# A change to a kernel

A Trainium2 kernel in raw Bass. Each change is traced through the code before it is run; then its result is given, and at the end why.

## The inputs

From the reference program:

~~~python
kernel_name = 'mk_adaln_ffn_d1_seqx_r8_42eab4'
~~~

The reference program's inputs, by name, type and shape:

~~~text
x: float32 [64, 32, 512]
cond_128: float32 [64, 128]
L0_cond_W0: float32 [128, 128]
L0_cond_b0: float32 [128]
L0_cond_W1: float32 [128, 128]
L0_cond_b1: float32 [128]
L0_cond_W2: float32 [128, 8]
L0_cond_b2: float32 [8]
L0_cond_weight: float32 [8, 32, 32, 1]
L0_cond_bias_k: float32 [8, 32]
L0_ffn_gate_w: float32 [512, 8]
L0_ffn_up_w: float32 [512, 1024]
L0_ffn_down_w: float32 [1024, 512]
L0_ffn_fc1_w: float32 [512, 256]
L0_ffn_fc2_w: float32 [256, 512]
L0_ffn_expert_w: float32 [256, 256]
L0_ffn_ln_gamma: float32 [512]
L0_ffn_ln_beta: float32 [512]
~~~

## The kernel

This version passes the check below. Parts that the changes do not touch are left out, as marked.

~~~python
import concourse.bass as bass
from concourse import mybir
from contextlib import ExitStack
def adaln_ffn_kernel(
    nc: bass.Bass,
    x: bass.AP,
    mlp: bass.AP,
    kernels: bass.AP,
    latents: bass.AP,
    experts: bass.AP,
    up_w: bass.AP,
    down_w: bass.AP,
    affine: bass.AP,
    out: bass.AP,
):
    fp32 = mybir.dt.float32
    f32r = mybir.dt.float32r
    ALU = mybir.AluOpType
    ACT = mybir.ActivationFunctionType
    AX = mybir.AxisListType
    NB, C, HID = x.shape
    D = mlp.shape[0]
    K = mlp.shape[1] - NB - 2 * D - 2
    SR = kernels.shape[0]
    FIRST, LAST = slice(0, K), slice(SR - K, SR)
    INT = up_w.shape[1]
    LAT = experts.shape[0]
    NE = latents.shape[1] - LAT
    P = 128
    G = P // C
    NT = NB // G
    TB = 4
    TOK = TB * P
    NBLK = NT // TB
    HC, IC, LC = HID // P, INT // P, LAT // P
    EPS = 1e-5
    ONE_BITS = 0x3F800000
    GC = 96
    WB = 4
    UPC = INT // 4
    DNC = IC // 4
    UP_BANK = [m % WB for m in range(IC)]
    LAT_BANK = [0, 1]
    GATE_BANK = 2
    MIX_BANK = [3, 0, 2, 3]
    MIX0_BANK = [7, 4, 7, 4]
    TOP_BANK = 1
    x_v = x.rearrange("(n g) c h -> (g c) n h", g=G)
    out_v = out.rearrange("(n g) c h -> (g c) n h", g=G)
    up_v = up_w.rearrange("(k p) n -> p k n", p=P)
    down_v = down_w.rearrange("(k p) n -> p k n", p=P)
    latents_v = latents.rearrange("(k p) n -> p k n", p=P)
    experts_v = experts.rearrange("(k p) n -> p k n", p=P)
    aggb_dram = nc.dram_tensor("aggb_dram", (NB * C,), fp32).ap()
    ctx = ExitStack()
    with ctx:
        def sb(name, shape, dt=fp32):
            return ctx.enter_context(nc.sbuf_tensor(name, shape, dt))
        def sem(name):
            return ctx.enter_context(nc.semaphore(name))
        up_hi = sb("up_hi", [P, HC, INT], f32r)
        up_lo = sb("up_lo", [P, HC, INT], f32r)
# ... lines 63 to 71 left out
        sq_hi = sb("sq_hi", [P, IC, TOK], f32r)
        sq_lo = sb("sq_lo", [P, IC, TOK], f32r)
# ... lines 74 to 77 left out
        relu_sq = sb("relu_sq", [P, 2, TOK])
        y_buf = sb("y_buf", [P, 2, HID])
        late = sb("late", [P, IC * HID])
        up_raw = late[:, :].rearrange("p (k n) -> p k n", k=HC)
# ... lines 82 to 90 left out
        agg = sb("agg", [P, NT, C])
        mix = sb("mix", [P, TB, P])
# ... lines 93 to 106 left out
        w2_sb = mlp_sb[:, NB + 2 * D:NB + 2 * D + K]
        b0_sb = mlp_sb[:, NB + 2 * D + K:NB + 2 * D + K + 1]
        b1_sb = mlp_sb[:, NB + 2 * D + K + 1:NB + 2 * D + K + 2]
        kernels_sb = sb("kernels_sb", [SR, kernels.shape[1]])
        weight_raw = kernels_sb[:, 0:C * C]
        bias_raw = kernels_sb[:, C * C:C * C + C]
        b2_sb = kernels_sb[0:1, C * C + C:C * C + C + K]
        hid1 = sb("hid1", [D, NB])
        hid2 = sb("hid2", [D, NB])
        att_exp = sb("att_exp", [NB, K])
        att = relu_sq[0:NB, 0, 0:SR]
        att_T = relu_sq[0:2 * K, 1, 0:NB]
        att_parts = sq_hi[0:SR, C * C // TOK, 0:NB]
        weight_parts = sq_hi[0:SR, 0:C * C // TOK, :].rearrange("k a n -> k (a n)")
        bias_parts = sq_lo[0:2 * K, 0, :]
        neg_max = sb("neg_max", [NB, 1])
        exp_sum = sb("exp_sum", [NB, 1])
        exp_inv = sb("exp_inv", [NB, 1])
        att_bias = y_buf[0:2 * K, 0, 0:TOK]
        aggb_rows = sb("aggb_rows", [NB, C])
        gate_sb = experts_sb[0:2 * NE, 0, 0:TOK]
        ident = sb("ident", [P, P])
        logits = sb("logits", [P, TB, NE])
        ones = sq_lo[0:2 * K, 1, 0:P]
        half = sb("half", [P, 1])
        warm = sb("warm", [P, 1])
        ps = ctx.enter_context(nc.psum_tensor("ps", [P, 8, TOK], fp32))
        H1 = ps[:, 4, 64:64 + NB]
        H2 = ps[:, 4, 128:128 + NB]
        LOGIT = ps[0:NB, 4, 192:192 + K]
        ATT_T = ps[0:SR, 4, 256:256 + NB]
        IDLE = ps[0:GC, 0, 0:2 * GC]
        AGG_B = ps[:, 1, :]
        AGGB_ROWS = ps[0:NB, 3, 0:C]
        TOP = ps[:, TOP_BANK, 0:TB * 2 * NE].rearrange("p (t s n) -> p t n s", t=TB, s=2)
        Q = [ps[:, 6, :], ps[:, 7, :]]
        AGG = ps[:, 5, :].rearrange("p (c b) -> p c b", b=NB)
        def agg_src(q, g, tiles):
            return AGG[q * C:(q + 1) * C, :, g:tiles * G:G]
        def agg_part(g, q):
            return agg[g * C:(g + 1) * C, :, q:C:G].rearrange("i n c -> i c n")
        def mix_part(g, q):
            return mix[g * C:(g + 1) * C, :, g * C + q:(g + 1) * C:G].rearrange("i t c -> i c t")
        def shared(t):
            return ps[:, 4 + t % 2, :]
        def routed(t):
            return ps[:, 6 + t % 2, :]
        def last_shared(half):
            return [shared(TB - 1), ps[:, LAT_BANK[0], :]][half][:, 0:HID // 2]
        mlp_loaded = sem("mlp_loaded")
        kernels_loaded = sem("kernels_loaded")
        experts_loaded = sem("experts_loaded")
        x_loaded = sem("x_loaded")
        up_loaded = [sem(f"up_loaded{i}") for i in range(4)]
        latents_loaded = sem("latents_loaded")
        down_loaded = [sem(f"down_loaded{i}") for i in range(4)]
        affine_loaded = sem("affine_loaded")
        stored = [sem(f"stored{t}") for t in range(TB)]
        zeroed = sem("zeroed")
        const_ready = sem("const_ready")
        dve_const = sem("dve_const")
        warmed = sem("warmed")
        h1_done = sem("h1_done")
        gelu_done = sem("gelu_done")
        h2_done = sem("h2_done")
        logit_done = sem("logit_done")
        max_done = sem("max_done")
        exp_done = sem("exp_done")
        inv_done = sem("inv_done")
        att_done = sem("att_done")
        attT_done = sem("attT_done")
        attT_copied = sem("attT_copied")
        att_hi_ready = sem("att_hi_ready")
        att_lo_ready = sem("att_lo_ready")
        weight_hi_ready = sem("weight_hi_ready")
        weight_lo_ready = sem("weight_lo_ready")
        attb_hi_ready = sem("attb_hi_ready")
        attb_lo_ready = sem("attb_lo_ready")
        agg_done = sem("agg_done")
        q_done = sem("q_done")
        q_hi_ready = sem("q_hi_ready")
        q_lo_ready = sem("q_lo_ready")
        attb_ready = sem("attb_ready")
        aggb_done = sem("aggb_done")
        aggb_copied = sem("aggb_copied")
        rows_done = sem("rows_done")
        rows_copied = sem("rows_copied")
        rows_stored = sem("rows_stored")
        aggb_loaded = sem("aggb_loaded")
        mix0_act = sem("mix0_act")
        mix0_dve = sem("mix0_dve")
        agg_act = sem("agg_act")
        agg_dve = sem("agg_dve")
        up_hi_ready = sem("up_hi_ready")
        up_lo_ready = sem("up_lo_ready")
        fc1_hi_ready = sem("fc1_hi_ready")
        fc1_lo_ready = sem("fc1_lo_ready")
        gate_hi_ready = sem("gate_hi_ready")
        gate_lo_ready = sem("gate_lo_ready")
# ... lines 206 to 209 left out
        h_ready = sem("h_ready")
# ... lines 211 to 236 left out
        def wait_past(eng, semaphore, value):
            if not (isinstance(value, int) and value == 0):
                eng.wait_ge(semaphore, value)
        block = ctx.enter_context(nc.Block())
        @block.sync
        def _(sp):
            sp.dma_start(mlp_sb[:, :], mlp).then_inc(mlp_loaded, 16)
            sp.dma_start(kernels_sb[:, :], kernels).then_inc(kernels_loaded, 16)
            sp.dma_start(experts_sb[:, :, :], experts_v).then_inc(experts_loaded, 16)
            sp.dma_start(x_cur[:, :, :], x_v[:, 0:TB, :]).then_inc(x_loaded, 16)
            for i in range(4):
                sp.dma_start(up_raw[:, :, i * UPC:(i + 1) * UPC],
                             up_v[:, :, i * UPC:(i + 1) * UPC]).then_inc(up_loaded[i], 16)
            sp.wait_ge(rows_copied, 1)
            sp.dma_start(aggb_dram.rearrange("(b o) -> b o", o=C), aggb_rows[:, :]).then_inc(rows_stored, 16)
            sp.dma_start(latents_sb[:, :, :], latents_v).then_inc(latents_loaded, 16)
            sp.dma_start(affine_sb[:, :, :], affine.partition_broadcast(P)).then_inc(affine_loaded, 16)
            sp.wait_ge(rows_stored, 16)
            sp.dma_start(agg_b[:, TOK:], aggb_dram[TOK:].partition_broadcast(P)).then_inc(aggb_loaded, 16)
            sp.wait_ge(up_hi_ready, 4)
            sp.wait_ge(up_lo_ready, IC)
            for i in range(4):
                sp.dma_start(down_raw[:, i * DNC:(i + 1) * DNC, :],
                             down_v[:, i * DNC:(i + 1) * DNC, :]).then_inc(down_loaded[i], 16)
            def load_next_x(b):
                sp.wait_ge(mix_done, HC * (b + 1))
                sp.wait_ge(xbeta_ready, b + 1)
                sp.dma_start(x_cur[:, :, :], x_v[:, bass.ds((b + 1) * TB, TB), :]).then_inc(x_loaded, 16)
            def store_block(b, tiles=TB):
                for t in range(tiles):
                    sp.wait_ge(final_done, TB * b + t + 1)
                    sp.dma_start(out_v[:, bass.ds(b * TB + t, 1), :],
                                 out_buf[:, t:t + 1, :]).then_inc(stored[t], 16)
            with sp.Fori(0, NBLK - 1) as b:
                load_next_x(b)
                store_block(b)
            store_block(NBLK - 1, TB - 1)
            for half in (0, 1):
                cols = slice(half * HID // 2, (half + 1) * HID // 2)
                sp.wait_ge(final_done, NT + half)
                sp.dma_start(out_v[:, NT - 1:NT, cols], out_buf[:, TB - 1:TB, cols]).then_inc(stored[TB - 1], 16)
            for t in range(TB - 1):
                sp.wait_ge(stored[t], 16 * NBLK)
            sp.wait_ge(stored[TB - 1], 16 * (NBLK + 1))
        @block.gpsimd
        def _(pool):
# ... lines 283 to 285 left out
                                    base=0, pattern=[[-1, P]], channel_multiplier=1).then_inc(const_ready, 1)
            nc.gpsimd.memset(mix[:, :, :], 0.0).then_inc(const_ready, 1)
            nc.gpsimd.memset(half[:, :], -0.5).then_inc(const_ready, 1)
            pool.wait_ge(fc1_hi_ready, 1)
            nc.gpsimd.tensor_tensor(fc1_lo[:, :, :], fc1_raw, fc1_hi[:, :, :].bitcast(fp32),
                                    ALU.subtract).then_inc(fc1_lo_ready, 1)
            pool.wait_ge(gate_hi_ready, 1)
            nc.gpsimd.tensor_tensor(gate_hl[:, :, NE:2 * NE], gate_raw, gate_hl[:, :, 0:NE].bitcast(fp32),
                                    ALU.subtract).then_inc(gate_lo_ready, 1)
            pool.wait_ge(agg_act, 2 * G)
            pool.wait_ge(agg_dve, 2 * G)
            def next_mix(b):
                pool.wait_ge(mix_done, HC * (b + 1))
                pool.wait_ge(xbeta_ready, b + 1)
# ... lines 300 to 310 left out
            def inverse_deviations(b):
                for t in range(TB):
                    pool.wait_ge(mv_done, 2 * (TB * b + t + 1))
                    nc.gpsimd.tensor_tensor(rstd[:, :], mv[:, 1:2], half[:, :], ALU.pow).then_inc(rstd_done, 1)
# ... lines 315 to 326 left out
            inverse_deviations(NBLK - 1)
        @block.scalar
        def _(act):
            act.wait_ge(dve_const, 1)
            nc.scalar.activation(warm[:, :], warm[:, :], ACT.Gelu).then_inc(warmed, 1)
            act.wait_ge(mlp_loaded, 16)
            act.wait_ge(h1_done, 1)
# ... lines 334 to 339 left out
            act.wait_ge(max_done, 1)
            nc.scalar.activation(att_exp[:, :], LOGIT, ACT.Exp, bias=neg_max[:, :],
                                 accum_out=exp_sum[:, :]).then_inc(exp_done, 1)
            def split_up(i):
                cols = slice(i * UPC, (i + 1) * UPC)
                act.wait_ge(up_loaded[i], 16)
                nc.scalar.copy(up_hi[:, :, cols], up_raw[:, :, cols]).then_inc(up_hi_ready, 1)
            def q_high(lc):
                act.wait_ge(q_done, lc + 1)
                nc.scalar.copy(q_hi[:, lc, :], Q[lc]).then_inc(q_hi_ready, 1)
            def mix_high(b, chunks=range(HC)):
                for c in chunks:
                    act.wait_ge(h_ready, HC * b + c + 1)
                    nc.scalar.copy(h_hi[:, c, :], h_full[:, c % 2, :]).then_inc(h_hi_ready, 1)
            act.wait_ge(const_ready, 2)
            act.wait_ge(agg_done, 1)
            for q in (0, 1):
                for g in range(G):
                    nc.scalar.copy(mix_part(g, q), agg_src(q, g, TB)).then_inc(mix0_act, 1)
            split_up(0)
            act.wait_ge(aggb_done, 1)
            nc.scalar.copy(agg_b[:, 0:TOK], AGG_B).then_inc(aggb_copied, 1)
            act.wait_ge(rows_done, 1)
            nc.scalar.copy(aggb_rows[:, :], AGGB_ROWS).then_inc(rows_copied, 1)
            split_up(1)
            mix_high(0, [0])
            mix_high(0, [1, 2, 3])
            split_up(2)
            split_up(3)
            for q in (0, 1):
                for g in range(G):
                    nc.scalar.copy(agg_part(g, q), agg_src(q, g, NT)).then_inc(agg_act, 1)
            act.wait_ge(latents_loaded, 16)
            nc.scalar.copy(fc1_hi[:, :, :], fc1_raw).then_inc(fc1_hi_ready, 1)
            act.wait_ge(dve_const, 2)
# ... lines 375 to 417 left out
        def _(dve):
            nc.vector.memset(warm[:, :], 0.0).then_inc(dve_const, 1)
            nc.vector.memset(gate_hl[:, :, :].bitcast(mybir.dt.uint32), 0).then_inc(dve_const, 1)
            nc.vector.memset(ones[:, :].bitcast(mybir.dt.uint32), ONE_BITS).then_inc(dve_const, 1)
            dve.wait_ge(kernels_loaded, 16)
            nc.vector.tensor_copy(weight_parts, weight_raw).then_inc(weight_hi_ready, 1)
            dve.wait_ge(weight_hi_ready, 1)
            nc.vector.tensor_tensor(weight_parts[LAST, :], weight_raw[LAST, :], weight_parts[LAST, :].bitcast(fp32),
                                    ALU.subtract).then_inc(weight_lo_ready, 1)
            dve.wait_ge(logit_done, 1)
            nc.vector.tensor_reduce(neg_max[:, :], LOGIT, AX.X, ALU.max, negate=True).then_inc(max_done, 1)
            dve.wait_ge(exp_done, 1)
            nc.vector.reciprocal(exp_inv[:, :], exp_sum[:, :]).then_inc(inv_done, 1)
            dve.wait_ge(inv_done, 1)
            nc.vector.tensor_scalar(att.rearrange("b (g k) -> b g k", k=K),
                                    att_exp[:, :].unsqueeze(1).to_broadcast([NB, SR // K, K]),
                                    exp_inv[:, :], None, ALU.mult).then_inc(att_done, 1)
            dve.wait_ge(attT_done, 1)
            nc.vector.tensor_copy(att_parts[:, :], ATT_T).then_inc(att_hi_ready, 1)
            dve.wait_ge(att_hi_ready, 1)
            nc.vector.tensor_tensor(att_parts[FIRST, :], ATT_T[FIRST, :], att_parts[FIRST, :].bitcast(fp32),
                                    ALU.subtract).then_inc(att_lo_ready, 1)
            nc.vector.tensor_copy(att_T[:, :], ATT_T[0:2 * K, :]).then_inc(attT_copied, 1)
            dve.wait_ge(attT_copied, 1)
            nc.vector.tensor_tensor(
                att_bias.rearrange("k (b o) -> k b o", o=C),
                att_T[:, 0:TOK // C].unsqueeze(2).to_broadcast([2 * K, TOK // C, C]),
                bias_raw[0:2 * K, :].unsqueeze(1).to_broadcast([2 * K, TOK // C, C]),
                ALU.mult).then_inc(attb_ready, 1)
            dve.wait_ge(attb_ready, 1)
            nc.vector.tensor_copy(bias_parts, att_bias).then_inc(attb_hi_ready, 1)
            dve.wait_ge(attb_hi_ready, 1)
            nc.vector.tensor_tensor(bias_parts[FIRST, :], att_bias[FIRST, :], bias_parts[FIRST, :].bitcast(fp32),
                                    ALU.subtract).then_inc(attb_lo_ready, 1)
            def split_up(m, n=1):
                cols = slice(m * P, (m + n) * P)
                dve.wait_ge(up_hi_ready, (m + n - 1) * P // UPC + 1)
                nc.vector.tensor_tensor(up_lo[:, :, cols], up_raw[:, :, cols],
                                        up_hi[:, :, cols].bitcast(fp32), ALU.subtract).then_inc(up_lo_ready, n)
            def q_low(lc):
                dve.wait_ge(q_hi_ready, lc + 1)
                nc.vector.tensor_tensor(q_lo[:, lc, :], Q[lc], q_hi[:, lc, :].bitcast(fp32),
                                        ALU.subtract).then_inc(q_lo_ready, 1)
            def mix_bias(b, c):
                dve.wait_ge(mix_done, HC * b + c + 1)
                bank = MIX0_BANK[c] if isinstance(b, int) and b == 0 else MIX_BANK[c]
                wait_past(dve, h_hi_ready, HC * b + max(c - 1, 0))
                wait_past(dve, h_lo_ready, HC * b + max(c - 1, 0))
                nc.vector.tensor_tensor(h_full[:, c % 2, :], ps[:, bank, :],
                                        agg_b[:, bass.ds(b * TOK, TOK)], ALU.add).then_inc(h_ready, 1)
            def mix_low(b, c):
                dve.wait_ge(h_hi_ready, HC * b + c + 1)
                nc.vector.tensor_tensor(h_lo[:, c, :], h_full[:, c % 2, :], h_hi[:, c, :].bitcast(fp32),
                                        ALU.subtract).then_inc(h_lo_ready, 1)
            dve.wait_ge(const_ready, 2)
            dve.wait_ge(agg_done, 1)
            for q in (2, 3):
                for g in range(G):
                    nc.vector.tensor_copy(mix_part(g, q), agg_src(q, g, TB)).then_inc(mix0_dve, 1)
            split_up(0, 2)
            dve.wait_ge(aggb_copied, 1)
            mix_bias(0, 0)
            split_up(2)
            mix_low(0, 0)
            mix_bias(0, 1)
            split_up(3)
            mix_low(0, 1)
            mix_bias(0, 2)
            mix_low(0, 2)
            mix_bias(0, 3)
            mix_low(0, 3)
            split_up(4, 2)
            split_up(6, 2)
            for q in (2, 3):
                for g in range(G):
                    nc.vector.tensor_copy(agg_part(g, q), agg_src(q, g, NT)).then_inc(agg_dve, 1)
            def split_square(b, m):
                dve.wait_ge(square_done, IC * b + m + 1)
                nc.vector.tensor_copy(sq_hi[:, m, :], relu_sq[:, m % 2, :]).then_inc(sq_hi_ready, 1)
# ... lines 497 to 607 left out
        def _(pe):
            def stay_warm(n):
                for i in range(n):
                    nc.tensor.matmul(IDLE, gate_hl[:, 0, :], gate_hl[:, 1:3, :], start=True, stop=True)
            def fold_expert(lc, half, m):
                cols = slice(half * HID // 2, (half + 1) * HID // 2)
                return nc.tensor.matmul(Q[lc][:, cols], expert_T[:, m, lc * P:(lc + 1) * P],
                                        fc2_raw[:, m, cols], start=(m == 0), stop=(m == LC - 1))
            pe.wait_ge(dve_const, 3)
            stay_warm(11)
            pe.wait_ge(mlp_loaded, 16)
            nc.tensor.matmul(H1, w0_sb, cond_T, start=True, stop=True).then_inc(h1_done, 1)
            stay_warm(5)
            pe.wait_ge(gelu_done, 1)
            nc.tensor.matmul(H2, w1_sb, hid1[:, :], start=True, stop=True).then_inc(h2_done, 1)
            stay_warm(4)
            pe.wait_ge(kernels_loaded, 16)
            pe.wait_ge(gelu_done, 2)
            nc.tensor.matmul(LOGIT, hid2[:, :], w2_sb, start=True, stop=False)
            nc.tensor.matmul(LOGIT, ones[0:1, 0:NB].bitcast(fp32), b2_sb, start=False, stop=True).then_inc(logit_done, 1)
            stay_warm(1)
            pe.wait_ge(experts_loaded, 16)
            fold_expert(0, 0, 0)
            stay_warm(1)
            pe.wait_ge(const_ready, 1)
            pe.wait_ge(att_done, 1)
            nc.tensor.transpose(ATT_T, att[:, :], ident[0:NB, 0:NB]).then_inc(attT_done, 1)
            fold_expert(0, 0, 1)
            pe.wait_ge(weight_lo_ready, 1)
            pe.wait_ge(att_lo_ready, 1)
            for c in range(C // G):
                last = nc.tensor.matmul(AGG[:, c, :], weight_parts[:, c * P:(c + 1) * P], att_parts[:, :],
                                        start=True, stop=True)
            last.then_inc(agg_done, 1)
            pe.wait_ge(attT_copied, 1)
            nc.tensor.matmul(AGGB_ROWS, att_T[0:K, :], bias_raw[0:K, :], start=True, stop=True).then_inc(rows_done, 1)
            stay_warm(1)
            pe.wait_ge(attb_lo_ready, 1)
            nc.tensor.matmul(AGG_B, ones[:, :], bias_parts, start=True, stop=True).then_inc(aggb_done, 1)
            stay_warm(3)
            def mix_chunk(b, c, bank):
                for t in range(TB):
                    last = nc.tensor.matmul(ps[:, bank, t * P:(t + 1) * P],
                                            x_cur[:, t, c * P:(c + 1) * P], mix[:, t, :], start=True, stop=True)
                last.then_inc(mix_done, 1)
            pe.wait_ge(x_loaded, 16)
            pe.wait_ge(mix0_act, 2 * G)
            pe.wait_ge(mix0_dve, 2 * G)
            mix_chunk(0, 0, MIX0_BANK[0])
            mix_chunk(0, 1, MIX0_BANK[1])
            pe.wait_ge(h_ready, 1)
            mix_chunk(0, 2, MIX0_BANK[2])
            fold_expert(0, 1, 0)
            def three_products(dst, a_hi, a_lo, b_hi, b_lo, first, last):
                nc.tensor.matmul(dst, a_hi, b_hi, start=first, stop=False)
                nc.tensor.matmul(dst, a_hi, b_lo, start=False, stop=False)
                return nc.tensor.matmul(dst, a_lo, b_hi, start=False, stop=last)
            def up_chunk(m, c):
                cols = slice(m * P, (m + 1) * P)
                return three_products(ps[:, UP_BANK[m], :], up_hi[:, c, cols], up_lo[:, c, cols],
                                      h_hi[:, c, :], h_lo[:, c, :], c == 0, c == HC - 1)
            def up_first_block():
                for c in range(HC):
                    pe.wait_ge(h_hi_ready, c + 1)
                    pe.wait_ge(h_lo_ready, c + 1)
                    for m in range(WB):
                        if c == 0:
                            pe.wait_ge(up_lo_ready, m + 1)
                        if c == 0 and m == 3:
                            pe.wait_ge(rows_copied, 1)
                        last = up_chunk(m, c)
                        if c == HC - 1:
                            last.then_inc(up_done, 1)
                    if c == 0:
                        pe.wait_ge(h_ready, 2)
                        mix_chunk(0, 3, MIX0_BANK[3])
                fold_expert(0, 1, 1).then_inc(q_done, 1)
                pe.wait_ge(h_ready, 3)
                for half in (0, 1):
                    for m in range(LC):
                        last = fold_expert(1, half, m)
                last.then_inc(q_done, 1)
                for m in range(WB, IC):
                    pe.wait_ge(up_lo_ready, m + 1)
                    pe.wait_ge(relu_done, m - WB + 1)
                    for c in range(HC):
                        last = up_chunk(m, c)
# ... lines 695 to 723 left out
            def wait_for_logits(b):
                pe.wait_ge(lat_lo_ready, LC * b + 2)
                pe.wait_ge(gate_copied, b + 1)
            def logits_to_rows():
                for t in range(TB):
                    last = nc.tensor.transpose(ps[:, TOP_BANK, t * 2 * NE:(t + 1) * 2 * NE],
                                               gate_sb[:, t * P:(t + 1) * P], ident[0:2 * NE, 0:2 * NE])
                last.then_inc(logits_done, 1)
            def down_product(b, first_block=False, last_block=False):
                for t in range(TB):
# ... lines 734 to 742 left out
                    if last_block and t == 0:
                        wait_for_logits(b)
                        logits_to_rows()
                    if first_block and t == 1:
                        pe.wait_ge(agg_act, 2 * G)
                        pe.wait_ge(agg_dve, 2 * G)
                    if last_block and t == TB - 1:
                        for half in (0, 1):
                            cols = slice(half * HID // 2, (half + 1) * HID // 2)
# ... lines 752 to 792 left out
_OUTS = [((64, 32, 512), 'float32')]
def kernel(x, cond_128, L0_cond_W0, L0_cond_b0, L0_cond_W1, L0_cond_b1, L0_cond_W2, L0_cond_b2, L0_cond_weight,
# ... lines 795 to 822 left out
    for name, value in ins.items():
        v = _np.ascontiguousarray(value)
        arrays[f"in_{name}_dram"] = v
        args.append(nc.dram_tensor(f"in_{name}_dram", v.shape, _mybir.dt.from_np(v.dtype), kind="ExternalInput").ap())
    for i, (shape, dtype) in enumerate(_OUTS):
        dt = _mybir.dt.from_np(_np.dtype(dtype))
        args.append(nc.dram_tensor(f"out_{i}_dram", shape, dt, kind="ExternalOutput").ap())
# ... lines 830 to 834 left out
~~~

## The check

Each version is built for the chip and then run in the instruction-level simulator with its race detector on. The run must end, and the outputs must be finite and agree with the reference within bounds. A version can fail by a data race, a semaphore race, a deadlock, NaN or inf, wrong values, a read of memory that it has not written, or a refusal by the build. The simulator fills memory that was never written with NaN and refuses most reads of bytes that still belong to an earlier tile.

## Change 1, to the kernel above

~~~diff
--- before.py
+++ after.py
@@ -21,8 +21,7 @@
     NB, C, HID = x.shape
     D = mlp.shape[0]
     K = mlp.shape[1] - NB - 2 * D - 2
-    SR = kernels.shape[0]
-    FIRST, LAST = slice(0, K), slice(SR - K, SR)
+    KH = 4
     INT = up_w.shape[1]
     LAT = experts.shape[0]
     NE = latents.shape[1] - LAT
@@ -34,16 +33,15 @@
     NBLK = NT // TB
     HC, IC, LC = HID // P, INT // P, LAT // P
     EPS = 1e-5
-    ONE_BITS = 0x3F800000
     GC = 96
     WB = 4
-    UPC = INT // 4
+    UP_COLS = [(0, 1), (1, 1), (2, 2), (4, 2), (6, 2)]
     DNC = IC // 4
     UP_BANK = [m % WB for m in range(IC)]
     LAT_BANK = [0, 1]
     GATE_BANK = 2
     MIX_BANK = [3, 0, 2, 3]
-    MIX0_BANK = [7, 4, 7, 4]
+    MIX0_BANK = [5, 4, 5, 4]
     TOP_BANK = 1
     x_v = x.rearrange("(n g) c h -> (g c) n h", g=G)
     out_v = out.rearrange("(n g) c h -> (g c) n h", g=G)
@@ -51,6 +49,7 @@
     down_v = down_w.rearrange("(k p) n -> p k n", p=P)
     latents_v = latents.rearrange("(k p) n -> p k n", p=P)
     experts_v = experts.rearrange("(k p) n -> p k n", p=P)
+    weight_v = kernels[0:K, 0:C * C].rearrange("(a k) (o i) -> o a k i", k=KH, i=C)
     aggb_dram = nc.dram_tensor("aggb_dram", (NB * C,), fp32).ap()
     ctx = ExitStack()
     with ctx:
@@ -107,46 +106,47 @@
         w2_sb = mlp_sb[:, NB + 2 * D:NB + 2 * D + K]
         b0_sb = mlp_sb[:, NB + 2 * D + K:NB + 2 * D + K + 1]
         b1_sb = mlp_sb[:, NB + 2 * D + K + 1:NB + 2 * D + K + 2]
-        kernels_sb = sb("kernels_sb", [SR, kernels.shape[1]])
-        weight_raw = kernels_sb[:, 0:C * C]
-        bias_raw = kernels_sb[:, C * C:C * C + C]
-        b2_sb = kernels_sb[0:1, C * C + C:C * C + C + K]
+        weight_raw = sb("weight_raw", [P, K // KH, C])
+        weight_rep = sb("weight_rep", [P, K // KH, G, C])
+        weight_T = sb("weight_T", [P, C, K])
+        bias_sb = sb("bias_sb", [K, C + K])
+        bias_raw = bias_sb[:, 0:C]
+        b2_sb = bias_sb[0:1, C:C + K]
+        sel_g = sb("sel_g", [NB, G])
+        sel = sb("sel", [NB, G, C])
+        in_tile = sb("in_tile", [NB, NT])
+        att_tiles = sb("att_tiles", [NB, NT, K])
+        att_P = sb("att_P", [P, NT, K])
         hid1 = sb("hid1", [D, NB])
         hid2 = sb("hid2", [D, NB])
         att_exp = sb("att_exp", [NB, K])
-        att = relu_sq[0:NB, 0, 0:SR]
-        att_T = relu_sq[0:2 * K, 1, 0:NB]
-        att_parts = sq_hi[0:SR, C * C // TOK, 0:NB]
-        weight_parts = sq_hi[0:SR, 0:C * C // TOK, :].rearrange("k a n -> k (a n)")
-        bias_parts = sq_lo[0:2 * K, 0, :]
+        att = sb("att", [NB, K])
+        att_T = sb("att_T", [K, NB])
+        first_terms = relu_sq[:, :, :].rearrange("p a (t o k) -> p (a t) o k", o=C, k=K)
+        rest_terms = y_buf[:, :, :].rearrange("p a (t o k) -> p (a t) o k", o=C, k=K)
         neg_max = sb("neg_max", [NB, 1])
         exp_sum = sb("exp_sum", [NB, 1])
         exp_inv = sb("exp_inv", [NB, 1])
-        att_bias = y_buf[0:2 * K, 0, 0:TOK]
+        att_bias = y_buf[0:K, 0, 0:TOK]
         aggb_rows = sb("aggb_rows", [NB, C])
         gate_sb = experts_sb[0:2 * NE, 0, 0:TOK]
         ident = sb("ident", [P, P])
         logits = sb("logits", [P, TB, NE])
-        ones = sq_lo[0:2 * K, 1, 0:P]
+        ones = sb("ones", [K, P])
         half = sb("half", [P, 1])
         warm = sb("warm", [P, 1])
         ps = ctx.enter_context(nc.psum_tensor("ps", [P, 8, TOK], fp32))
         H1 = ps[:, 4, 64:64 + NB]
         H2 = ps[:, 4, 128:128 + NB]
         LOGIT = ps[0:NB, 4, 192:192 + K]
-        ATT_T = ps[0:SR, 4, 256:256 + NB]
+        ATT_T = ps[0:K, 4, 256:256 + NB]
+        ATT_P = ps[:, 4, 320:320 + NT * K].rearrange("p (t k) -> p t k", k=K)
+        WEIGHT_T = ps[:, 5, 0:K * C]
         IDLE = ps[0:GC, 0, 0:2 * GC]
         AGG_B = ps[:, 1, :]
         AGGB_ROWS = ps[0:NB, 3, 0:C]
         TOP = ps[:, TOP_BANK, 0:TB * 2 * NE].rearrange("p (t s n) -> p t n s", t=TB, s=2)
         Q = [ps[:, 6, :], ps[:, 7, :]]
-        AGG = ps[:, 5, :].rearrange("p (c b) -> p c b", b=NB)
-        def agg_src(q, g, tiles):
-            return AGG[q * C:(q + 1) * C, :, g:tiles * G:G]
-        def agg_part(g, q):
-            return agg[g * C:(g + 1) * C, :, q:C:G].rearrange("i n c -> i c n")
-        def mix_part(g, q):
-            return mix[g * C:(g + 1) * C, :, g * C + q:(g + 1) * C:G].rearrange("i t c -> i c t")
         def shared(t):
             return ps[:, 4 + t % 2, :]
         def routed(t):
@@ -154,10 +154,11 @@
         def last_shared(half):
             return [shared(TB - 1), ps[:, LAT_BANK[0], :]][half][:, 0:HID // 2]
         mlp_loaded = sem("mlp_loaded")
-        kernels_loaded = sem("kernels_loaded")
+        weight_loaded = sem("weight_loaded")
+        bias_loaded = sem("bias_loaded")
         experts_loaded = sem("experts_loaded")
         x_loaded = sem("x_loaded")
-        up_loaded = [sem(f"up_loaded{i}") for i in range(4)]
+        up_loaded = [sem(f"up_loaded{i}") for i in range(len(UP_COLS))]
         latents_loaded = sem("latents_loaded")
         down_loaded = [sem(f"down_loaded{i}") for i in range(4)]
         affine_loaded = sem("affine_loaded")
@@ -176,13 +177,18 @@
         att_done = sem("att_done")
         attT_done = sem("attT_done")
         attT_copied = sem("attT_copied")
-        att_hi_ready = sem("att_hi_ready")
-        att_lo_ready = sem("att_lo_ready")
-        weight_hi_ready = sem("weight_hi_ready")
-        weight_lo_ready = sem("weight_lo_ready")
-        attb_hi_ready = sem("attb_hi_ready")
-        attb_lo_ready = sem("attb_lo_ready")
-        agg_done = sem("agg_done")
+        sel_g_ready = sem("sel_g_ready")
+        sel_ready = sem("sel_ready")
+        weight_rep_ready = sem("weight_rep_ready")
+        weightT_done = sem("weightT_done")
+        weightT_copied = sem("weightT_copied")
+        att_tiles_ready = sem("att_tiles_ready")
+        attP_done = sem("attP_done")
+        attP_copied = sem("attP_copied")
+        first_terms_ready = sem("first_terms_ready")
+        first_agg_ready = sem("first_agg_ready")
+        rest_terms_ready = sem("rest_terms_ready")
+        rest_agg_ready = sem("rest_agg_ready")
         q_done = sem("q_done")
         q_hi_ready = sem("q_hi_ready")
         q_lo_ready = sem("q_lo_ready")
@@ -195,10 +201,9 @@
         aggb_loaded = sem("aggb_loaded")
         mix0_act = sem("mix0_act")
         mix0_dve = sem("mix0_dve")
-        agg_act = sem("agg_act")
-        agg_dve = sem("agg_dve")
         up_hi_ready = sem("up_hi_ready")
         up_lo_ready = sem("up_lo_ready")
+        up_lo_pool = sem("up_lo_pool")
         fc1_hi_ready = sem("fc1_hi_ready")
         fc1_lo_ready = sem("fc1_lo_ready")
         gate_hi_ready = sem("gate_hi_ready")
@@ -241,20 +246,21 @@
         @block.sync
         def _(sp):
             sp.dma_start(mlp_sb[:, :], mlp).then_inc(mlp_loaded, 16)
-            sp.dma_start(kernels_sb[:, :], kernels).then_inc(kernels_loaded, 16)
+            sp.dma_start(bias_sb[:, :], kernels[0:K, C * C:]).then_inc(bias_loaded, 16)
             sp.dma_start(experts_sb[:, :, :], experts_v).then_inc(experts_loaded, 16)
             sp.dma_start(x_cur[:, :, :], x_v[:, 0:TB, :]).then_inc(x_loaded, 16)
-            for i in range(4):
-                sp.dma_start(up_raw[:, :, i * UPC:(i + 1) * UPC],
-                             up_v[:, :, i * UPC:(i + 1) * UPC]).then_inc(up_loaded[i], 16)
+            for i, (m, n) in enumerate(UP_COLS):
+                cols = slice(m * P, (m + n) * P)
+                sp.dma_start(up_raw[:, :, cols], up_v[:, :, cols]).then_inc(up_loaded[i], 16)
             sp.wait_ge(rows_copied, 1)
             sp.dma_start(aggb_dram.rearrange("(b o) -> b o", o=C), aggb_rows[:, :]).then_inc(rows_stored, 16)
             sp.dma_start(latents_sb[:, :, :], latents_v).then_inc(latents_loaded, 16)
             sp.dma_start(affine_sb[:, :, :], affine.partition_broadcast(P)).then_inc(affine_loaded, 16)
             sp.wait_ge(rows_stored, 16)
             sp.dma_start(agg_b[:, TOK:], aggb_dram[TOK:].partition_broadcast(P)).then_inc(aggb_loaded, 16)
-            sp.wait_ge(up_hi_ready, 4)
-            sp.wait_ge(up_lo_ready, IC)
+            sp.wait_ge(up_hi_ready, IC)
+            sp.wait_ge(up_lo_ready, 5)
+            sp.wait_ge(up_lo_pool, 3)
             for i in range(4):
                 sp.dma_start(down_raw[:, i * DNC:(i + 1) * DNC, :],
                              down_v[:, i * DNC:(i + 1) * DNC, :]).then_inc(down_loaded[i], 16)
@@ -286,14 +292,45 @@
                                     base=0, pattern=[[-1, P]], channel_multiplier=1).then_inc(const_ready, 1)
             nc.gpsimd.memset(mix[:, :, :], 0.0).then_inc(const_ready, 1)
             nc.gpsimd.memset(half[:, :], -0.5).then_inc(const_ready, 1)
+            pool.wait_ge(bias_loaded, 16)
+            pool.wait_ge(attT_copied, 1)
+            nc.gpsimd.tensor_tensor(
+                att_bias.rearrange("k (b o) -> k b o", o=C),
+                att_T[:, 0:TOK // C].unsqueeze(2).to_broadcast([K, TOK // C, C]),
+                bias_raw.unsqueeze(1).to_broadcast([K, TOK // C, C]),
+                ALU.mult).then_inc(attb_ready, 1)
+            for m in (0, 1, 3):
+                cols = slice(m * P, (m + 1) * P)
+                pool.wait_ge(up_hi_ready, [1, 2, 4, 4][m])
+                nc.gpsimd.tensor_tensor(up_lo[:, :, cols], up_raw[:, :, cols], up_hi[:, :, cols].bitcast(fp32),
+                                        ALU.subtract).then_inc(up_lo_pool, 1)
+            pool.wait_ge(weightT_copied, 1)
+            pool.wait_ge(attP_copied, 1)
+            pool.wait_ge(aggb_done, 1)
+            for j in range(1, NBLK):
+                if j > 1:
+                    pool.wait_ge(rest_agg_ready, j - 1)
+                nc.gpsimd.tensor_tensor(
+                    rest_terms,
+                    weight_T[:, :, :].unsqueeze(1).to_broadcast([P, TB, C, K]),
+                    att_P[:, j * TB:(j + 1) * TB, :].unsqueeze(2).to_broadcast([P, TB, C, K]),
+                    ALU.mult).then_inc(rest_terms_ready, 1)
+                pool.wait_ge(rest_terms_ready, 3 * j - 2)
+                nc.gpsimd.tensor_tensor(rest_terms[:, :, :, 0:4], rest_terms[:, :, :, 0:4], rest_terms[:, :, :, 4:8],
+                                        ALU.add).then_inc(rest_terms_ready, 1)
+                pool.wait_ge(rest_terms_ready, 3 * j - 1)
+                nc.gpsimd.tensor_tensor(rest_terms[:, :, :, 0:2], rest_terms[:, :, :, 0:2], rest_terms[:, :, :, 2:4],
+                                        ALU.add).then_inc(rest_terms_ready, 1)
+                pool.wait_ge(rest_terms_ready, 3 * j)
+                nc.gpsimd.tensor_tensor(agg[:, j * TB:(j + 1) * TB, :], rest_terms[:, :, :, 0],
+                                        rest_terms[:, :, :, 1], ALU.add).then_inc(rest_agg_ready, 1)
             pool.wait_ge(fc1_hi_ready, 1)
             nc.gpsimd.tensor_tensor(fc1_lo[:, :, :], fc1_raw, fc1_hi[:, :, :].bitcast(fp32),
                                     ALU.subtract).then_inc(fc1_lo_ready, 1)
             pool.wait_ge(gate_hi_ready, 1)
             nc.gpsimd.tensor_tensor(gate_hl[:, :, NE:2 * NE], gate_raw, gate_hl[:, :, 0:NE].bitcast(fp32),
                                     ALU.subtract).then_inc(gate_lo_ready, 1)
-            pool.wait_ge(agg_act, 2 * G)
-            pool.wait_ge(agg_dve, 2 * G)
+            pool.wait_ge(rest_agg_ready, NBLK - 1)
             def next_mix(b):
                 pool.wait_ge(mix_done, HC * (b + 1))
                 pool.wait_ge(xbeta_ready, b + 1)
@@ -327,6 +364,8 @@
             inverse_deviations(NBLK - 1)
         @block.scalar
         def _(act):
+            for k in range(KH):
+                act.dma_start(weight_raw[k * C:(k + 1) * C, :, :], weight_v[:, :, k, :]).then_inc(weight_loaded, 16)
             act.wait_ge(dve_const, 1)
             nc.scalar.activation(warm[:, :], warm[:, :], ACT.Gelu).then_inc(warmed, 1)
             act.wait_ge(mlp_loaded, 16)
@@ -340,10 +379,19 @@
             act.wait_ge(max_done, 1)
             nc.scalar.activation(att_exp[:, :], LOGIT, ACT.Exp, bias=neg_max[:, :],
                                  accum_out=exp_sum[:, :]).then_inc(exp_done, 1)
+            act.wait_ge(inv_done, 1)
+            nc.scalar.mul(att[:, :], att_exp[:, :], exp_inv[:, 0:1]).then_inc(att_done, 1)
+            act.wait_ge(attT_done, 1)
+            nc.scalar.copy(att_T[:, :], ATT_T).then_inc(attT_copied, 1)
+            act.wait_ge(attP_done, 1)
+            nc.scalar.copy(att_P[:, :, :], ATT_P).then_inc(attP_copied, 1)
+            act.wait_ge(rows_done, 1)
+            nc.scalar.copy(aggb_rows[:, :], AGGB_ROWS).then_inc(rows_copied, 1)
             def split_up(i):
-                cols = slice(i * UPC, (i + 1) * UPC)
+                m, n = UP_COLS[i]
+                cols = slice(m * P, (m + n) * P)
                 act.wait_ge(up_loaded[i], 16)
-                nc.scalar.copy(up_hi[:, :, cols], up_raw[:, :, cols]).then_inc(up_hi_ready, 1)
+                nc.scalar.copy(up_hi[:, :, cols], up_raw[:, :, cols]).then_inc(up_hi_ready, n)
             def q_high(lc):
                 act.wait_ge(q_done, lc + 1)
                 nc.scalar.copy(q_hi[:, lc, :], Q[lc]).then_inc(q_hi_ready, 1)
@@ -352,23 +400,19 @@
                     act.wait_ge(h_ready, HC * b + c + 1)
                     nc.scalar.copy(h_hi[:, c, :], h_full[:, c % 2, :]).then_inc(h_hi_ready, 1)
             act.wait_ge(const_ready, 2)
-            act.wait_ge(agg_done, 1)
-            for q in (0, 1):
-                for g in range(G):
-                    nc.scalar.copy(mix_part(g, q), agg_src(q, g, TB)).then_inc(mix0_act, 1)
-            split_up(0)
+            act.wait_ge(first_agg_ready, 1)
+            for g in (0, 1):
+                r = slice(g * C, (g + 1) * C)
+                nc.scalar.copy(mix[r, :, r], agg[r, 0:TB, :]).then_inc(mix0_act, 1)
             act.wait_ge(aggb_done, 1)
             nc.scalar.copy(agg_b[:, 0:TOK], AGG_B).then_inc(aggb_copied, 1)
-            act.wait_ge(rows_done, 1)
-            nc.scalar.copy(aggb_rows[:, :], AGGB_ROWS).then_inc(rows_copied, 1)
+            split_up(0)
             split_up(1)
             mix_high(0, [0])
+            split_up(2)
             mix_high(0, [1, 2, 3])
-            split_up(2)
             split_up(3)
-            for q in (0, 1):
-                for g in range(G):
-                    nc.scalar.copy(agg_part(g, q), agg_src(q, g, NT)).then_inc(agg_act, 1)
+            split_up(4)
             act.wait_ge(latents_loaded, 16)
             nc.scalar.copy(fc1_hi[:, :, :], fc1_raw).then_inc(fc1_hi_ready, 1)
             act.wait_ge(dve_const, 2)
@@ -418,40 +462,41 @@
         def _(dve):
             nc.vector.memset(warm[:, :], 0.0).then_inc(dve_const, 1)
             nc.vector.memset(gate_hl[:, :, :].bitcast(mybir.dt.uint32), 0).then_inc(dve_const, 1)
-            nc.vector.memset(ones[:, :].bitcast(mybir.dt.uint32), ONE_BITS).then_inc(dve_const, 1)
-            dve.wait_ge(kernels_loaded, 16)
-            nc.vector.tensor_copy(weight_parts, weight_raw).then_inc(weight_hi_ready, 1)
-            dve.wait_ge(weight_hi_ready, 1)
-            nc.vector.tensor_tensor(weight_parts[LAST, :], weight_raw[LAST, :], weight_parts[LAST, :].bitcast(fp32),
-                                    ALU.subtract).then_inc(weight_lo_ready, 1)
+            nc.vector.memset(ones[:, :], 1.0).then_inc(dve_const, 1)
+            dve.wait_ge(const_ready, 1)
+            nc.vector.tensor_reduce(sel_g[:, :], ident[0:NB, 0:NB].rearrange("b (t g) -> b g t", g=G), AX.X,
+                                    ALU.add).then_inc(sel_g_ready, 1)
+            nc.vector.tensor_reduce(in_tile[:, :], ident[0:NB, 0:NB].rearrange("b (t g) -> b t g", g=G), AX.X,
+                                    ALU.add).then_inc(sel_g_ready, 1)
+            dve.wait_ge(sel_g_ready, 1)
+            nc.vector.tensor_copy(sel[:, :, :], sel_g[:, :].unsqueeze(2).to_broadcast([NB, G, C])).then_inc(sel_ready, 1)
+            dve.wait_ge(weight_loaded, 16 * KH)
+            nc.vector.tensor_copy(weight_rep[:, :, :, :],
+                                  weight_raw[:, :, :].unsqueeze(2).to_broadcast([P, K // KH, G, C])
+                                  ).then_inc(weight_rep_ready, 1)
+            dve.wait_ge(weightT_done, 1)
+            nc.vector.tensor_copy(weight_T[:, :, :], WEIGHT_T.rearrange("p (k o) -> p o k", o=C)
+                                  ).then_inc(weightT_copied, 1)
             dve.wait_ge(logit_done, 1)
             nc.vector.tensor_reduce(neg_max[:, :], LOGIT, AX.X, ALU.max, negate=True).then_inc(max_done, 1)
             dve.wait_ge(exp_done, 1)
             nc.vector.reciprocal(exp_inv[:, :], exp_sum[:, :]).then_inc(inv_done, 1)
             dve.wait_ge(inv_done, 1)
-            nc.vector.tensor_scalar(att.rearrange("b (g k) -> b g k", k=K),
-                                    att_exp[:, :].unsqueeze(1).to_broadcast([NB, SR // K, K]),
-                                    exp_inv[:, :], None, ALU.mult).then_inc(att_done, 1)
-            dve.wait_ge(attT_done, 1)
-            nc.vector.tensor_copy(att_parts[:, :], ATT_T).then_inc(att_hi_ready, 1)
-            dve.wait_ge(att_hi_ready, 1)
-            nc.vector.tensor_tensor(att_parts[FIRST, :], ATT_T[FIRST, :], att_parts[FIRST, :].bitcast(fp32),
-                                    ALU.subtract).then_inc(att_lo_ready, 1)
-            nc.vector.tensor_copy(att_T[:, :], ATT_T[0:2 * K, :]).then_inc(attT_copied, 1)
-            dve.wait_ge(attT_copied, 1)
+            dve.wait_ge(sel_g_ready, 2)
+            nc.vector.scalar_tensor_tensor(
+                out=att_tiles[:, :, :], in0=att_exp[:, :].unsqueeze(1).to_broadcast([NB, NT, K]),
+                scalar=exp_inv[:, 0:1], in1=in_tile[:, :].unsqueeze(2).to_broadcast([NB, NT, K]),
+                op0=ALU.mult, op1=ALU.mult).then_inc(att_tiles_ready, 1)
+            dve.wait_ge(weightT_copied, 1)
+            dve.wait_ge(attP_done, 1)
             nc.vector.tensor_tensor(
-                att_bias.rearrange("k (b o) -> k b o", o=C),
-                att_T[:, 0:TOK // C].unsqueeze(2).to_broadcast([2 * K, TOK // C, C]),
-                bias_raw[0:2 * K, :].unsqueeze(1).to_broadcast([2 * K, TOK // C, C]),
-                ALU.mult).then_inc(attb_ready, 1)
-            dve.wait_ge(attb_ready, 1)
-            nc.vector.tensor_copy(bias_parts, att_bias).then_inc(attb_hi_ready, 1)
-            dve.wait_ge(attb_hi_ready, 1)
-            nc.vector.tensor_tensor(bias_parts[FIRST, :], att_bias[FIRST, :], bias_parts[FIRST, :].bitcast(fp32),
-                                    ALU.subtract).then_inc(attb_lo_ready, 1)
+                first_terms, weight_T[:, :, :].unsqueeze(1).to_broadcast([P, TB, C, K]),
+                ATT_P[:, 0:TB, :].unsqueeze(2).to_broadcast([P, TB, C, K]), ALU.mult).then_inc(first_terms_ready, 1)
+            dve.wait_ge(first_terms_ready, 1)
+            nc.vector.tensor_reduce(agg[:, 0:TB, :], first_terms, AX.X, ALU.add).then_inc(first_agg_ready, 1)
             def split_up(m, n=1):
                 cols = slice(m * P, (m + n) * P)
-                dve.wait_ge(up_hi_ready, (m + n - 1) * P // UPC + 1)
+                dve.wait_ge(up_hi_ready, m + n)
                 nc.vector.tensor_tensor(up_lo[:, :, cols], up_raw[:, :, cols],
                                         up_hi[:, :, cols].bitcast(fp32), ALU.subtract).then_inc(up_lo_ready, n)
             def q_low(lc):
@@ -470,17 +515,15 @@
                 nc.vector.tensor_tensor(h_lo[:, c, :], h_full[:, c % 2, :], h_hi[:, c, :].bitcast(fp32),
                                         ALU.subtract).then_inc(h_lo_ready, 1)
             dve.wait_ge(const_ready, 2)
-            dve.wait_ge(agg_done, 1)
-            for q in (2, 3):
-                for g in range(G):
-                    nc.vector.tensor_copy(mix_part(g, q), agg_src(q, g, TB)).then_inc(mix0_dve, 1)
-            split_up(0, 2)
+            dve.wait_ge(first_agg_ready, 1)
+            for g in (2, 3):
+                r = slice(g * C, (g + 1) * C)
+                nc.vector.tensor_copy(mix[r, :, r], agg[r, 0:TB, :]).then_inc(mix0_dve, 1)
             dve.wait_ge(aggb_copied, 1)
             mix_bias(0, 0)
-            split_up(2)
             mix_low(0, 0)
             mix_bias(0, 1)
-            split_up(3)
+            split_up(2)
             mix_low(0, 1)
             mix_bias(0, 2)
             mix_low(0, 2)
@@ -488,9 +531,6 @@
             mix_low(0, 3)
             split_up(4, 2)
             split_up(6, 2)
-            for q in (2, 3):
-                for g in range(G):
-                    nc.vector.tensor_copy(agg_part(g, q), agg_src(q, g, NT)).then_inc(agg_dve, 1)
             def split_square(b, m):
                 dve.wait_ge(square_done, IC * b + m + 1)
                 nc.vector.tensor_copy(sq_hi[:, m, :], relu_sq[:, m % 2, :]).then_inc(sq_hi_ready, 1)
@@ -614,50 +654,51 @@
                 return nc.tensor.matmul(Q[lc][:, cols], expert_T[:, m, lc * P:(lc + 1) * P],
                                         fc2_raw[:, m, cols], start=(m == 0), stop=(m == LC - 1))
             pe.wait_ge(dve_const, 3)
-            stay_warm(11)
+            stay_warm(10)
             pe.wait_ge(mlp_loaded, 16)
             nc.tensor.matmul(H1, w0_sb, cond_T, start=True, stop=True).then_inc(h1_done, 1)
-            stay_warm(5)
+            stay_warm(2)
             pe.wait_ge(gelu_done, 1)
             nc.tensor.matmul(H2, w1_sb, hid1[:, :], start=True, stop=True).then_inc(h2_done, 1)
-            stay_warm(4)
-            pe.wait_ge(kernels_loaded, 16)
+            pe.wait_ge(const_ready, 1)
+            pe.wait_ge(weight_rep_ready, 1)
+            for a in range(K // KH):
+                last = nc.tensor.transpose(WEIGHT_T[:, a * P:(a + 1) * P],
+                                           weight_rep[:, a, :, :].rearrange("p g i -> p (g i)"), ident[:, :])
+            last.then_inc(weightT_done, 1)
+            pe.wait_ge(bias_loaded, 16)
+            nc.tensor.matmul(LOGIT, ones[0:1, 0:NB], b2_sb, start=True, stop=False)
             pe.wait_ge(gelu_done, 2)
-            nc.tensor.matmul(LOGIT, hid2[:, :], w2_sb, start=True, stop=False)
-            nc.tensor.matmul(LOGIT, ones[0:1, 0:NB].bitcast(fp32), b2_sb, start=False, stop=True).then_inc(logit_done, 1)
-            stay_warm(1)
+            nc.tensor.matmul(LOGIT, hid2[:, :], w2_sb, start=False, stop=True).then_inc(logit_done, 1)
+            stay_warm(2)
             pe.wait_ge(experts_loaded, 16)
             fold_expert(0, 0, 0)
-            stay_warm(1)
-            pe.wait_ge(const_ready, 1)
+            pe.wait_ge(sel_ready, 1)
+            pe.wait_ge(att_tiles_ready, 1)
+            nc.tensor.matmul(ATT_P.rearrange("p t k -> p (t k)"), sel[:, :, :].rearrange("b g i -> b (g i)"),
+                             att_tiles[:, :, :].rearrange("b t k -> b (t k)"),
+                             start=True, stop=True).then_inc(attP_done, 1)
             pe.wait_ge(att_done, 1)
             nc.tensor.transpose(ATT_T, att[:, :], ident[0:NB, 0:NB]).then_inc(attT_done, 1)
             fold_expert(0, 0, 1)
-            pe.wait_ge(weight_lo_ready, 1)
-            pe.wait_ge(att_lo_ready, 1)
-            for c in range(C // G):
-                last = nc.tensor.matmul(AGG[:, c, :], weight_parts[:, c * P:(c + 1) * P], att_parts[:, :],
-                                        start=True, stop=True)
-            last.then_inc(agg_done, 1)
             pe.wait_ge(attT_copied, 1)
-            nc.tensor.matmul(AGGB_ROWS, att_T[0:K, :], bias_raw[0:K, :], start=True, stop=True).then_inc(rows_done, 1)
-            stay_warm(1)
-            pe.wait_ge(attb_lo_ready, 1)
-            nc.tensor.matmul(AGG_B, ones[:, :], bias_parts, start=True, stop=True).then_inc(aggb_done, 1)
-            stay_warm(3)
+            nc.tensor.matmul(AGGB_ROWS, att_T[:, :], bias_raw, start=True, stop=True).then_inc(rows_done, 1)
+            fold_expert(0, 1, 0)
+            fold_expert(0, 1, 1).then_inc(q_done, 1)
+            pe.wait_ge(attb_ready, 1)
+            nc.tensor.matmul(AGG_B, ones[:, :], att_bias, start=True, stop=True).then_inc(aggb_done, 1)
             def mix_chunk(b, c, bank):
                 for t in range(TB):
                     last = nc.tensor.matmul(ps[:, bank, t * P:(t + 1) * P],
                                             x_cur[:, t, c * P:(c + 1) * P], mix[:, t, :], start=True, stop=True)
                 last.then_inc(mix_done, 1)
             pe.wait_ge(x_loaded, 16)
-            pe.wait_ge(mix0_act, 2 * G)
-            pe.wait_ge(mix0_dve, 2 * G)
+            pe.wait_ge(mix0_act, 2)
+            pe.wait_ge(mix0_dve, 2)
             mix_chunk(0, 0, MIX0_BANK[0])
             mix_chunk(0, 1, MIX0_BANK[1])
             pe.wait_ge(h_ready, 1)
             mix_chunk(0, 2, MIX0_BANK[2])
-            fold_expert(0, 1, 0)
             def three_products(dst, a_hi, a_lo, b_hi, b_lo, first, last):
                 nc.tensor.matmul(dst, a_hi, b_hi, start=first, stop=False)
                 nc.tensor.matmul(dst, a_hi, b_lo, start=False, stop=False)
@@ -671,8 +712,10 @@
                     pe.wait_ge(h_hi_ready, c + 1)
                     pe.wait_ge(h_lo_ready, c + 1)
                     for m in range(WB):
-                        if c == 0:
-                            pe.wait_ge(up_lo_ready, m + 1)
+                        if c == 0 and m == 2:
+                            pe.wait_ge(up_lo_ready, 1)
+                        elif c == 0:
+                            pe.wait_ge(up_lo_pool, [1, 2, 2, 3][m])
                         if c == 0 and m == 3:
                             pe.wait_ge(rows_copied, 1)
                         last = up_chunk(m, c)
@@ -681,14 +724,12 @@
                     if c == 0:
                         pe.wait_ge(h_ready, 2)
                         mix_chunk(0, 3, MIX0_BANK[3])
-                fold_expert(0, 1, 1).then_inc(q_done, 1)
-                pe.wait_ge(h_ready, 3)
                 for half in (0, 1):
                     for m in range(LC):
                         last = fold_expert(1, half, m)
                 last.then_inc(q_done, 1)
                 for m in range(WB, IC):
-                    pe.wait_ge(up_lo_ready, m + 1)
+                    pe.wait_ge(up_lo_ready, m - WB + 2)
                     pe.wait_ge(relu_done, m - WB + 1)
                     for c in range(HC):
                         last = up_chunk(m, c)
@@ -743,9 +784,6 @@
                     if last_block and t == 0:
                         wait_for_logits(b)
                         logits_to_rows()
-                    if first_block and t == 1:
-                        pe.wait_ge(agg_act, 2 * G)
-                        pe.wait_ge(agg_dve, 2 * G)
                     if last_block and t == TB - 1:
                         for half in (0, 1):
                             cols = slice(half * HID // 2, (half + 1) * HID // 2)
~~~

### Trace

1. The diff in order.
- Constants: SR/FIRST/LAST give way to KH=4. UP_COLS has 5 pieces, and MIX0_BANK becomes [5,4,5,4].
- `weight_v` is a new DRAM view. `kernels_sb` is replaced by weight_raw, weight_rep, weight_T, bias_sb, sel_g, sel, in_tile, att_tiles, att_P, att, att_T and ones.
- PSUM: ATT_T shrinks to K rows. ATT_P sits in bank 4 columns 320 onward and WEIGHT_T in bank 5. AGG is removed.
- Semaphores are renamed; up_lo_pool, rest_* and attP_* are new.
- SP: bias load, five up loads, new waits before the down loads.
- Pool: att_bias product, three up_lo pieces, the remaining aggregates.
- ACT: four weight DMAs, the att product, ATT_T/ATT_P/rows copies, and block-0 mix copies for g 0,1.
- DVE: selectors, weight replication, first_terms and its reduction, mix copies for g 2,3.
- PE: weight transposes, LOGIT reordered, ATT_P matmul, earlier folds, changed up_lo waits, AGG waits removed.

2. Shapes. NB=64, C=32, HID=512 give G=4, NT=16, TB=4, NBLK=4, HC=4. The 0:4/4:8 slices fit K=8, and the up_lo pieces fit IC=8. first_terms has 4·32·8=1024 elements, equal to relu_sq's 2·512; y_buf matches too. ATT_P ends at column 320+128=448, inside bank 4.

3. Is the aggregate index right? weight_raw partition is (k,o), free (a,i). The transpose of weight_rep[:,a] puts (g,i) on partitions and a·128+k·32+o on columns, so the "(k o)" view has kernel 4a+k. sel_g[b,g] is one when b%4=g; in_tile[b,t] is one when b//4=t. ATT_P[(g,i),t,k] is therefore att[4t+g,k]. The copy `mix[r, :, r]` from `agg[r, 0:TB, :]` puts output o in columns g·32+o. The old formula gave the same layout. Values agree.

4. Do the up counts close? up_hi_ready goes 1,2,4,6,8. Pool waits 1,2,4 for m=0,1,3. DVE split_up(2) waits 3 and is released at 4. DVE adds 1+2+2=5 to up_lo_ready, and PE waits 2,3,4,5 for m=4..7: value 3 covers m=4,5 and 5 covers m=6,7. SP waits 8, 5 and 3 before overwriting up_raw. Counts are right, each with one incrementing engine.

5. Is there a cycle? ACT order is split 0, split 1, mix_high 0, split 2. mix_high 0 needs h_ready 1, which needs mix_done 1 and aggb_copied. Pool produces attb_ready before any up_hi wait. PE at c=0, m=3 needs up_lo_pool 3, reached after split 2. DVE reaches mix_bias(0,3) only after PE issues chunk 3, which needs h_ready 2 from an earlier DVE instruction. No cycle.

6. Pool's loop for j=1: terms raise rest_terms_ready to 1, waits are 1,2,3, and the last add raises rest_agg_ready to 1. j=2 waits for 1 and uses 4,5,6; j=3 ends at 9 and 3. The final wait is NBLK-1=3. y_buf holds att_bias until `pool.wait_ge(aggb_done, 1)`. Every operand is SBUF, legal for GpSimd. The first y_buf write in block 0 is in unprinted code.

7. Accumulation flags. LOGIT starts with the ones matmul and finishes with hid2; no other start lands in bank 4 between them. fold_expert(0,0,*) completes before (0,1,0) starts, so clearing bank 6's bits costs nothing.

8. Bank reuse by mix. Bank 5 chunk 0 follows the reading of WEIGHT_T through first_agg and the mix copies. Bank 4 chunk 1 follows ACT's ATT_P copy because mix0_act is incremented later on the same FIFO engine. Chunk 2 waits h_ready 1 and chunk 3 waits h_ready 2. Removing `wait_ge(h_ready, 3)` before Q[1] is sound, since bank 7 no longer holds a mix chunk.

9. SBUF growth: the new tiles total 256+1024+1024+160+16+512+64+512+512+32+256+512=4880 bytes, against 4256 removed if kernels has 1064 columns. The growth is 624 bytes; the whole total cannot be formed.

10. What orders accesses inside bank 4 around LOGIT? Previously PE waited gelu_done 2 before its first LOGIT matmul. Now `nc.tensor.matmul(LOGIT, ones[0:1, 0:NB], b2_sb, start=True, stop=False)` precedes `pe.wait_ge(gelu_done, 2)`. The second Gelu's input by the printed chain is H2, bank 4 columns 128:192, after h2_done; its lines are left out. The PE waits in between are const_ready, weight_rep_ready and bias_loaded, none of which depends on that Gelu. A PE write to bank 4, partitions 0..63, is thus likely unordered with an ACT read of that bank. Bytes differ, bank and quadrants do not.

11. The same question for ATT_P, with every line printed. PE writes ATT_P and increments attP_done, then waits only `att_done` and transposes into ATT_T, bank 4 partitions 0..7. DVE passes `dve.wait_ge(attP_done, 1)` and reads `ATT_P[:, 0:TB, :]`, bank 4 on all partitions. att_done comes from ACT after inv_done, and DVE's scalar_tensor_tensor also follows inv_done, so att_done is probably already up when the ATT_P matmul finishes. The transpose then runs just as DVE is released. DVE has no wait on attT_done, and PE has no wait on first_terms_ready there. Nothing orders this pair.

12. ACT then reads ATT_T and ATT_P in bank 4 after attT_done and attP_done, while DVE streams 1024 elements from ATT_P. No semaphore separates these either. The Trainium skill's PSUM page states that two engines on one bank and 32-partition quadrant collide, disjoint columns and read against read included, and that guarding must be by bank. The earlier code kept the rule for AGG: ACT took q 0,1 (partitions 0..63) and DVE q 2,3 (64..127).

13. Weighing. Arithmetic, counts and deadlock freedom hold. What stands is bank 4: the PE transpose into ATT_T against DVE's ATT_P read, ACT's reads beside that same read, and probably the early LOGIT write against the Gelu. Byte ranges never overlap, so a detector working only on addresses would let this through; that is the main doubt. Under bank rules the forecast is a data race in bank 4 during the prologue.

Verdict before the run: it fails with a data race (chance of passing: 42 in 100).

### Result

The version failed with a data race.

~~~text
PsumBankConflict: PSUM bank conflict (core 0): PE WRITE(ps) and the earlier Activation READ(ps) both use PSUM bank 4, partitions 0-31, and nothing orders them: the earlier instruction is Activation instruction #7 and engine PE is only synchronized with Activation instructions through #6.
Prior Instruction I-311 : ACT Activation wait:S[h2_done]>=1 out=[dt.float32@hid2_set:[[64, 128], [1, 64]]] in=[dt.float32@ps_set+2176:[[4096, 128], [1, 64]], dt.float32@mlp_sb_set+329:[[330, 128], [1, 1]], 1, 0] func=ActivationFunctionType.Gelu  update:S[gelu_done]++1
Current Instruction I-1156 :  PE Matmult wait:S[bias_loaded]>=16 out=[dt.float32@ps_set+2240:[[4096, 64], [1, 8]]] in=[dt.float32@bias_sb_set+32:[[40, 1], [1, 8]], dt.float32@ones_set:[[128, 1], [1, 64]]] start_tensor_calc=True stop_tensor_calc=False tile_size=(32, 64) tile_position=(0, 0) 
~~~

## Trying a fix

Step 10 found it: I-1156 is the ones matmul into `LOGIT`, waiting only bias_loaded; I-311 is the second Gelu, reading H2. Both use bank 4, partitions 0-31. Steps 11 and 12 name the same slip at `ATT_P`; having DVE read ACT's copy `att_P` mends both.

~~~diff
--- before.py
+++ after.py
@@ -489,8 +489,8 @@
                 op0=ALU.mult, op1=ALU.mult).then_inc(att_tiles_ready, 1)
             dve.wait_ge(weightT_copied, 1)
-            dve.wait_ge(attP_done, 1)
+            dve.wait_ge(attP_copied, 1)
             nc.vector.tensor_tensor(
                 first_terms, weight_T[:, :, :].unsqueeze(1).to_broadcast([P, TB, C, K]),
-                ATT_P[:, 0:TB, :].unsqueeze(2).to_broadcast([P, TB, C, K]), ALU.mult).then_inc(first_terms_ready, 1)
+                att_P[:, 0:TB, :].unsqueeze(2).to_broadcast([P, TB, C, K]), ALU.mult).then_inc(first_terms_ready, 1)
             dve.wait_ge(first_terms_ready, 1)
             nc.vector.tensor_reduce(agg[:, 0:TB, :], first_terms, AX.X, ALU.add).then_inc(first_agg_ready, 1)
@@ -668,6 +668,6 @@
             last.then_inc(weightT_done, 1)
             pe.wait_ge(bias_loaded, 16)
+            pe.wait_ge(gelu_done, 2)
             nc.tensor.matmul(LOGIT, ones[0:1, 0:NB], b2_sb, start=True, stop=False)
-            pe.wait_ge(gelu_done, 2)
             nc.tensor.matmul(LOGIT, hid2[:, :], w2_sb, start=False, stop=True).then_inc(logit_done, 1)
             stay_warm(2)
~~~

PE now writes `LOGIT` after both Gelus. ACT alone reads `ATT_T` and `ATT_P`, after `attT_done`, which follows both PE writes; the next PE write to bank 4 waits on `mix0_act`, later in ACT's order. No cycle arises, since `att_tiles_ready` precedes DVE's new wait. Counts and space stay the same. The main risk is a fault in unprinted code, such as the first `y_buf` write against Pool's `rest_terms`, hidden behind the first report. Chance of passing: 83 in 100.

The patched version passed the check.

The run confirms that with both hunks the check reports no fault; it was not run on a chip. The patch cures the fault. The LOGIT hunk gives up the overlap of the ones matmul with the second Gelu. The `att_P` hunk gives up DVE's direct PSUM read and makes it wait for ACT's copy; no run tested it alone. Another place to mend is LOGIT's bank: bank 2 has no printed use this early.

## Why change 1 failed

The deciding rule is that accesses by two engines to one PSUM bank and quadrant must be ordered, whatever their columns; the message applies it and the Trainium skill's PSUM page states it. Before the change, `pe.wait_ge(gelu_done, 2)` stood ahead of the first LOGIT matmul and protected the Gelu's read.

By that page, a true overlap in time raises `PSUM_COLLISION`, and the colliding read mostly gets wrong data. The result on a chip can be wrong when the Gelu and this matmul coincide; not run.

The trace in hindsight. The forecast was right. Step 10 decided it. It rested on the Gelu lines that are left out, and the message confirms them.

Step 13 is false in "Byte ranges never overlap": ACT's `ATT_P` copy reads bank 4 columns 320:448 and DVE's `ATT_P[:, 0:TB, :]` reads 320:352. Step 13 also set the `ATT_T` transpose against DVE's read first; the run stopped at the LOGIT write.

The pairs of steps 11 and 12 stand by the bank rule, but no run shows them. The patched version has neither: DVE waits on `attP_copied` and reads `att_P` in SBUF. The doubt whether disjoint columns escape the detector is settled.

To carry over. When a matmul is moved ahead of a wait, check every other engine's access to its PSUM bank and quadrant that the wait had ordered, including reads of unrelated columns.
